# A change to a kernel

A Trainium2 kernel in Tile for eight cores. Each change is traced through the code before it is run; then its result is given, and at the end why.

## The inputs

From the reference program:

~~~python
kernel_name = 'mk_sandwich_d1_jaxref_r4_80e32a'
~~~

The reference program's inputs, by name, type and shape, before any split over the cores:

~~~text
L0_attn_x: bfloat16 [8, 512, 256]
L0_attn_Wq: bfloat16 [256, 256]
L0_attn_bq: bfloat16 [256]
L0_attn_Wk: bfloat16 [256, 256]
L0_attn_bk: bfloat16 [256]
L0_attn_Wv: bfloat16 [256, 256]
L0_attn_bv: bfloat16 [256]
L0_attn_gamma: bfloat16 [1]
L0_ffn_W1: bfloat16 [8, 256, 1024]
L0_ffn_b1: bfloat16 [8, 1024]
L0_ffn_W2: bfloat16 [8, 1024, 256]
L0_ffn_b2: bfloat16 [8, 256]
L0_ffn_gate_W: bfloat16 [256, 8]
L0_ffn_shared_W: bfloat16 [256, 256]
L0_ffn_shared_b: bfloat16 [256]
L0_ffn_gamma: bfloat16 [256]
L0_ffn_beta: bfloat16 [256]
~~~

## The kernel

This version passes the check below. Parts that the changes do not touch are left out, as marked.

~~~python
from contextlib import ExitStack
import concourse.bass as bass
import concourse.tile as tile
from concourse import mybir
from concourse.libnrt import PhysicalAddress, get_dma_mask_from_physical, logical_to_physical_core_id
ACT = mybir.ActivationFunctionType
OP = mybir.AluOpType
AX = mybir.AxisListType
F32 = mybir.dt.float32
BF = mybir.dt.bfloat16
U32 = mybir.dt.uint32
I32 = mybir.dt.int32
F16 = mybir.dt.float16
POOL = mybir.EngineType.Pool
T, D, E, H = 4, 256, 8, 1024
NC = 8
NS = 1024
def input_shard_spec():
    return {"L0_attn_x": (("core_a", "core_b", "hbm"), None, None)}
def kernel(tc: tile.TileContext, ins: dict, outs: list) -> None:
    nc = tc.nc
    out = outs[0]
# ... lines 23 to 31 left out
    ):
        front = ExitStack()
        F = front.enter_context(tc.sbuf_pool(name="front", bufs=1))
        fpsum = ExitStack()
        pools = {1: fpsum.enter_context(tc.psum_pool(name="ps", bufs=7))}
        PW = fpsum.enter_context(tc.psum_pool(name="pw", bufs=1))
        def psum(shape, dt=F32, name="ps"):
            return pools[1].tile(shape, dt, name=name, tag=name)
        def psum2(shape, dt=F32, name="p2"):
            return pools[2].tile(shape, dt, name=name, tag=name)
        def warm(n, prev=None):
            for _ in range(n):
                i = nc.tensor.matmul(wps[:], ones[:], wide[:], start=True, stop=True)
                if prev is not None:
                    after(i, prev)
                prev = i
            return i
        def after(i, j):
            tc.add_manual_dep(i.ins, j.ins.name, mybir.DependencyInfo(mybir.DependencyClass.NoSync, mybir.DependencyReason.DATA),
                              reason="order on one engine")
            return i
        x = P.tile([128, T, D], BF, name="x")
        xr = x_in[0].rearrange("(t p) d -> p t d", p=128)
        wqk = F.tile([128, 4, D], BF, name="wqk")
        wv = F.tile([128, 2, D], BF, name="wv")
        wrow = F.tile([128, 2 * D], BF, name="wrow")
        nc.vector.memset(wrow[:], 0.0)
        gw = P.tile([128, 2, E], BF, name="gw")
        gam = P.tile([128, 1], BF, name="gam")
        vr = P.tile([128, 128], BF, name="vr")
        sw = P.tile([128, 2, D], BF, name="sw")
        b2 = P.tile([128, D], BF, name="b2")
        sb = P.tile([128, D], BF, name="sb")
        fgam = P.tile([128, D], BF, name="fgam")
        fbet = P.tile([128, D], BF, name="fbet")
# ... lines 67 to 75 left out
        w1 = [P.tile([128, 2, H], BF, name=f"w1_{e}") for e in range(E)]
        w2 = [P.tile([128, 8, D], BF, name=f"w2_{e}") for e in range(E)]
        nc.scalar.preload_act_table(ACT.Sqrt)
        ones = P.tile([128, 128], BF, name="ones")
        nc.vector.memset(ones[:], 1.0)
        wide = F.tile([128, 512], BF, name="wide")
        nc.vector.memset(wide[:], 0.0)
        wz = wide[:, 0:128]
        wps = PW.tile([128, 512], F32, name="wps")
        warm(5)
        idb = P.tile([128, 128], BF, name="idb")
# ... lines 87 to 89 left out
        xa = F.tile([128, T, D + 1], BF, name="xa")
        nc.gpsimd.memset(xa[:, :, D:D + 1], 1.0)
        eps5 = P.tile([128, 1], F32, name="eps5")
        nc.vector.memset(eps5[:], 1e-5)
        eps6 = P.tile([128, 1], BF, name="eps6")
        nc.vector.memset(eps6[:], 1e-6)
        srow = F.tile([128, D + 1], BF, name="srow")
        arow = F.tile([128, 2 * D], BF, name="arow")
        drow = F.tile([128, 2 * D], BF, name="drow")
        for row in (srow, arow, drow, b2, sb):
            nc.vector.memset(row[:], 0.0)
        idh = P.tile([128, 128], BF, name="idh")
# ... lines 102 to 112 left out
        tri = P.tile([128, 128], BF, name="tri")
        nc.gpsimd.affine_select(out=tri[:], in_=ones[:], compare_op=OP.is_gt, fill=0.0, base=0,
                                pattern=[[1, 128]], channel_multiplier=-1)
        ioS = P.tile([128, 512], F16, name="ioS")
        nc.gpsimd.iota(ioS[:], pattern=[[1, 512]], base=0, channel_multiplier=0, allow_small_or_imprecise_dtypes=True)
        M = P.tile([128, T, 2, 2], BF, name="M")
        nc.gpsimd.iota(M[:, :, :, 0], pattern=[[0, T * 2]], base=0, channel_multiplier=1, allow_small_or_imprecise_dtypes=True)
        combT = P.tile([128, 512], BF, name="combT")
        nc.gpsimd.memset(combT[:], 0.0)
        X3 = F.tile([128, 512], BF, name="X3")
        U3 = F.tile([128, D], BF, name="U3")
        ugh = F.tile([128, 2, 3, E], BF, name="ugh")
# ... lines 125 to 127 left out
        xs = P.tile([128, T, 2, 512], BF, name="xs")
        nc.gpsimd.memset(xs[:, :, :, 256:512], 0.0)
        ye = [P.tile([128, 2, 512], BF, name=f"ye{i}") for i in range(2)]
        for i in range(2):
            nc.gpsimd.memset(ye[i][:], 0.0)
        io8 = P.tile([128, T, 2, E], F32, name="io8")
        nc.gpsimd.iota(io8[:], pattern=[[0, T], [0, 2], [1, E]], base=0, channel_multiplier=0,
                       allow_small_or_imprecise_dtypes=True)
        manual = ExitStack()
        manual.enter_context(tc.manual_schedule(engines={mybir.EngineType.PE, mybir.EngineType.DVE, mybir.EngineType.Activation}))
        mv = P.tile([128, T, 2], F32, name="mv")
        sts = P.tile([128, T, 6], F32, name="sts")
        for t in range(T + 1):
            if t < T:
                nc.vector.bn_stats(sts[:, t, :], x[:, t, :])
            if t > 0:
                nc.vector.bn_aggr(mv[:, t - 1, :], sts[:, t - 1, :])
        xT = F.tile([128, 2, 512], BF, name="xT")
        W = F.tile([128, 2, 2 * D], BF, name="W")
# ... lines 147 to 152 left out
        for c in range(2):
            tp = psum([128, 512], BF)
            for b in range(4):
                nc.tensor.transpose(tp[:, b * 128:(b + 1) * 128], wqk[:, b, c * 128:(c + 1) * 128], idb[:])
            tps.append(tp)
        nc.scalar.copy(xT[:, 0, :], tps[0][:])
        sd = P.tile([128, T], F32, name="sd")
        nc.scalar.activation(sd[:], mv[:, :, 1], ACT.Sqrt, bias=eps5[:, 0:1])
        for c in range(2):
            nc.scalar.copy(W[:, c, :], tps[2 + c][:])
        warm(2)
        r1 = P.tile([128, T], F32, name="r1")
        nc.vector.reciprocal(r1[:], sd[:])
        for t in range(T):
            nc.vector.tensor_scalar(xa[:, t, 0:D], x[:, t, :], mv[:, t, 0:1], r1[:, t:t + 1], OP.subtract, OP.mult)
        S = F.tile([128, 2, D + 1], BF, name="S")
        sps = [psum([128 if m < 2 else 1, D + 1]) for m in range(3)]
        for t in range(T):
            for m in range(3):
# ... lines 172 to 175 left out
        rm = P.tile([128, 2], F32, name="rm")
# ... lines 177 to 180 left out
        gamf = P.tile([128, 1], F32, name="gamf")
        nc.vector.tensor_copy(gamf[:], gam[:])
        rmh = P.tile([128, 2, 2], BF, name="rmh")
        nc.vector.tensor_copy(rmh[:, 0, :], rm[:])
        nc.vector.tensor_sub(rmh[:, 1, :], rm[:], rmh[:, 0, :])
        wvg = F.tile([128, 2, D + 1], BF, name="wvg")
# ... lines 187 to 201 left out
        cols = P.tile([128, 82], F32, name="cols")
        nc.vector.tensor_copy(cols[:], tp[:, 0:82])
        nc.vector.tensor_scalar_mul(wvg[:, :, D], cols[:, 80:82], gamf[:, 0:1])
        bvb = P.tile([128, 2], BF, name="bvb")
        nc.vector.tensor_copy(bvb[:], cols[:, 80:82])
        A = F.tile([128, 2, 2 * D], BF, name="A")
        Dm = F.tile([128, 2, 2 * D], BF, name="Dm")
        aps = [psum([128, 512]), psum([128, 512]), psum([1, 512])]
        for k in range(2):
            nc.tensor.matmul(aps[2][:], S[:, k, D:D + 1], W[:, k, :], start=k == 0, stop=False)
        nc.tensor.matmul(aps[2][:], srow[:, D:D + 1], wrow[:], start=False, stop=True)
        nc.scalar.copy(arow[0:1, :], aps[2][:])
        ws = P.tile([128, 3], F32, name="ws")
        rh = P.tile([128, 2, 18], BF, name="rh")
        gwc = P.tile([128, 2, 9], F32, name="gwc")
        gm = P.tile([128, E], F32, name="gm")
# ... lines 218 to 223 left out
        for m in range(2):
            for k in range(2):
                nc.tensor.matmul(aps[m][:], S[:, k, m * 128:(m + 1) * 128], W[:, k, :], start=k == 0, stop=False)
            nc.tensor.matmul(aps[m][:], srow[:, m * 128:(m + 1) * 128], wrow[:], start=False, stop=True)
            nc.scalar.copy(A[:, m, :], aps[m][:])
            nc.vector.tensor_mul(Dm[:, m, :], aps[m][:], W[:, m, :])
            if m == 0:
                nc.gpsimd.tensor_mul(drow[0:1, :], arow[0:1, :], wrow[0:1, :])
        warm(1)
        gps = []
        for b in range(2):
            gp = psum([128, D])
            for k in range(2):
                nc.tensor.matmul(gp[:], W[:, k, D + b * 128:D + (b + 1) * 128], A[:, k, 0:D], start=k == 0, stop=False)
            nc.tensor.matmul(gp[:], wrow[:, D + b * 128:D + (b + 1) * 128], arow[:, 0:D], start=False, stop=True)
            gps.append(gp)
        nq = psum([128, 4])
        for c in (2, 3, 0, 1):
            for k in range(2):
                nc.tensor.matmul(nq[:, c:c + 1], Dm[:, k, c * 128:(c + 1) * 128], ones[:, 0:1], start=k == 0, stop=False)
            nc.tensor.matmul(nq[:, c:c + 1], drow[:, c * 128:(c + 1) * 128], ones[:, 0:1], start=False, stop=True)
        s4 = P.tile([128, 4], F32, name="s4")
        nc.scalar.activation(s4[:], nq[:], ACT.Sqrt)
        ik = P.tile([128, 2], F32, name="ik")
        nc.vector.reciprocal(ik[:], s4[:, 2:4])
        Gs = F.tile([128, 2, D], BF, name="Gs")
        nc.scalar.activation(Gs[:, 0, :], gps[0][:], ACT.Identity, scale=ik[:, 0:1])
        nc.vector.tensor_scalar_mul(Gs[:, 1, :], gps[1][:], ik[:, 1:2])
        lp = psum([128, T, 9])
        for t in range(T):
            for c in range(2):
                for q in range(2):
                    nc.tensor.matmul(lp[:, t, :], xT[:, c, t * 128:(t + 1) * 128], rh[:, c, q * 9:q * 9 + 9], start=c == 0 and q == 0, stop=c == 1 and q == 1)
        warm(1)
        ups = []
        for b in range(2):
            up = psum([128, D + 1])
            for j in range(2):
                nc.tensor.matmul(up[:], Gs[:, j, b * 128:(b + 1) * 128], wvg[:, j, :], start=j == 0, stop=j == 1)
            ups.append(up)
        ts = psum([128, 2])
        for b in range(2):
            for j in range(2):
                nc.tensor.matmul(ts[:, b:b + 1], Gs[:, j, b * 128:(b + 1) * 128], ones[:, 0:1], start=j == 0, stop=False)
            nc.tensor.matmul(ts[:, b:b + 1], arow[:, b * 128:(b + 1) * 128], eps6[:], start=False, stop=True)
        bs = psum([128, 1])
        for b in range(2):
            nc.tensor.matmul(bs[:], ones[:], bvb[:, b:b + 1], start=b == 0, stop=b == 1)
        l0 = P.tile([128, T, 9], F32, name="l0")
        nc.vector.tensor_copy(l0[:], lp[:])
        rd = P.tile([128, 2], F32, name="rd")
        nc.vector.scalar_tensor_tensor(rd[:], s4[:, 0:2], float(D), ts[:], OP.mult, OP.add)
        C3 = P.tile([128, T, 2], F32, name="C3")
        nc.vector.tensor_copy(C3[:, :, 0], sd[:])
        nc.vector.reciprocal(rd[:], rd[:])
        UT = F.tile([128, 2, D], BF, name="UT")
        nc.scalar.activation(UT[:, 0, :], ups[0][:, 0:D], ACT.Identity, scale=rd[:, 0:1])
        nc.vector.tensor_scalar_mul(UT[:, 1, :], ups[1][:, 0:D], rd[:, 1:2])
        nc.vector.scalar_tensor_tensor(C3[:, :, 1], sd[:], bs[:, 0:1], l0[:, :, E], OP.mult, OP.add)
        T3 = P.tile([128, 2, 2], F32, name="T3")
        for b in range(2):
            nc.vector.tensor_mul(T3[:, b, 0:1], ups[b][:, D:D + 1], rd[:, b:b + 1])
        nc.vector.scalar_tensor_tensor(T3[:, :, 1], s4[:, 0:2], gamf[:, 0:1], rd[:], OP.mult, OP.mult)
        CR = P.tile([128, T, 2, 3], BF, name="CR")
        UR = P.tile([128, 2, 2, 3], BF, name="UR")
        nc.vector.tensor_copy(CR[:, :, :, 0], C3[:])
        nc.vector.tensor_copy(UR[:, :, :, 0], T3[:])
        nc.vector.tensor_copy(CR[:, :, :, 2], C3[:])
        nc.vector.tensor_sub(CR[:, :, :, 1], C3[:], CR[:, :, :, 0])
        nc.vector.tensor_copy(UR[:, :, :, 1], T3[:])
        nc.vector.tensor_sub(UR[:, :, :, 2], T3[:], UR[:, :, :, 0])
        CRf = CR[:].rearrange("p t i j -> p t (i j)")
        URf = UR[:].rearrange("p b i j -> p b (i j)")
        warm(2)
        U = F.tile([128, 2, D], BF, name="U")
        ups = [psum([128, D], BF) for _ in range(2)]
        for b in range(2):
            for m in range(2):
                nc.tensor.transpose(ups[m][:, b * 128:(b + 1) * 128], UT[:, b, m * 128:(m + 1) * 128], idb[:])
        warm(1)
        nc.scalar.copy(U[:, 0, :], ups[0][:])
        nc.vector.tensor_copy(U[:, 1, :], ups[1][:])
        xtp = psum([6, 512], BF)
        for t in range(T):
            nc.tensor.transpose(xtp[:, t * 128:(t + 1) * 128], CRf[:, t, :], idb[:])
        utp = psum([6, D], BF)
        for b in range(2):
            nc.tensor.transpose(utp[:, b * 128:(b + 1) * 128], URf[:, b, :], idb[:])
        nc.scalar.copy(X3[0:6, :], xtp[:])
        nc.vector.tensor_copy(U3[0:6, :], utp[:])
        sde = P.tile([128, T], F32, name="sde")
        nc.vector.tensor_scalar(sde[:], mv[:, :, 1], 1e-5, 1e-5, OP.add, OP.mult)
        x1 = P.tile([128, T, D], F32, name="x1")
        mvz = P.tile([128, T, 2], F32, name="mvz")
        ug = psum([128, 3, E])
        zs = [psum([128, D]) for t in range(T)]
        for t in range(2):
            nc.tensor.matmul(zs[t][:], idb[:], x[:, t, :], start=True, stop=False)
        for m in range(2):
            for b in range(2):
                for q in range(2):
                    nc.tensor.matmul(ug[:, m, :], UT[:, b, m * 128:(m + 1) * 128], rh[:, b, q * 9:q * 9 + E], start=b == 0 and q == 0, stop=b == 1 and q == 1)
        for b in range(2):
            for q in range(2):
                nc.tensor.matmul(ug[0:6, 2, :], URf[:, b, :], rh[:, b, q * 9:q * 9 + E], start=b == 0 and q == 0, stop=b == 1 and q == 1)
        nc.vector.tensor_copy(ugh[:, 0, 0:2, :], ug[:, 0:2, :])
        nc.vector.tensor_copy(ugh[0:6, 0, 2, :], ug[0:6, 2, :])
        nc.vector.tensor_sub(ugh[:, 1, 0:2, :], ug[:, 0:2, :], ugh[:, 0, 0:2, :])
        nc.vector.tensor_sub(ugh[0:6, 1, 2, :], ug[0:6, 2, :], ugh[0:6, 0, 2, :])
        for t in range(T):
            zp = zs[t]
            if t >= 2:
                nc.tensor.matmul(zp[:], idb[:], x[:, t, :], start=True, stop=False)
            for k in range(2):
                nc.tensor.matmul(zp[:], xT[:, k, t * 128:(t + 1) * 128], U[:, k, :], start=False, stop=False)
            nc.tensor.matmul(zp[:], X3[:, t * 128:(t + 1) * 128], U3[:], start=False, stop=True)
            st = R.tile([128, 6], F32, name="st")
            nc.vector.bn_stats(st[:], zp[:])
            nc.vector.bn_aggr(mvz[:, t, :], st[:])
        vz = P.tile([128, T], F32, name="vz")
        nc.vector.tensor_add(vz[:], mvz[:, :, 1], sde[:])
        sdz = P.tile([128, T], F32, name="sdz")
        nc.scalar.activation(sdz[:], vz[:], ACT.Sqrt)
        la = psum([128, T, E])
        for t in range(T):
            for q in range(2):
                for k in range(2):
                    nc.tensor.matmul(la[:, t, :], xT[:, k, t * 128:(t + 1) * 128], ugh[:, q, k, :], start=q == 0 and k == 0, stop=False)
                nc.tensor.matmul(la[:, t, :], X3[:, t * 128:(t + 1) * 128], ugh[:, q, 2, :], start=False, stop=q == 1)
        warm(6)
        rz = P.tile([128, T], F32, name="rz")
        nc.vector.reciprocal(rz[:], sdz[:])
        mx = P.tile([128, T, 8], F32, name="mx")
        ix = P.tile([128, T, 8], U32, name="ix")
        v2 = P.tile([128, T], F32, name="v2")
        xb = P.tile([128, T], F32, name="xb")
        qs = P.tile([128, T], F32, name="qs")
        m2 = P.tile([128, T], F32, name="m2")
        m2q = P.tile([128, T], F32, name="m2q")
        lg = P.tile([128, T, E], F32, name="lg")
        for t in range(T):
            nc.vector.scalar_tensor_tensor(x1[:, t, :], zs[t][:], rz[:, t:t + 1], x[:, t, :], OP.mult, OP.add)
            sq = P.tile([128, D], BF, name=f"sq{t}")
            nc.scalar.activation(sq[:], x1[:, t, :], ACT.Square, accum_out=qs[:, t:t + 1])
            for _ in range(4):
                nc.tensor.matmul(wps[:, 0:D], ones[:], sq[:], start=True, stop=True)
            if t == 0:
                nc.vector.tensor_mul(xb[:], mvz[:, :, 0], rz[:])
                nc.vector.tensor_add(lg[:], la[:], l0[:, :, 0:E])
                nc.vector.tensor_add(m2[:], mv[:, :, 0], xb[:])
                nc.vector.tensor_tensor(lg[:], lg[:], rz[:].unsqueeze(2).broadcast_to([128, T, E]), OP.mult)
                nc.vector.tensor_mul(m2q[:], m2[:], m2[:])
            if t == 1:
                nc.vector.tensor_add(lg[:], lg[:], l0[:, :, 0:E])
            if t == 2:
                for u in range(T):
                    nc.vector.max(mx[:, u, :], lg[:, u, :])
        for t in range(T):
            nc.vector.max_index(ix[:, t, :], mx[:, t, :], lg[:, t, :])
        x1c = P.tile([128, T, D], F32, name="x1c")
        for t in range(T):
            nc.gpsimd.tensor_scalar(x1c[:, t, :], x1[:, t, :], xb[:, t:t + 1], None, OP.subtract)
        nc.vector.scalar_tensor_tensor(v2[:], qs[:], 1.0 / D, m2q[:], OP.mult, OP.subtract)
        sd2 = P.tile([128, T], F32, name="sd2")
        nc.scalar.activation(sd2[:], v2[:], ACT.Sqrt, bias=eps5[:, 0:1])
        ixf = P.tile([128, T, 2], F32, name="ixf")
        nc.vector.tensor_copy(ixf[:], ix[:, :, 0:2])
        r2 = P.tile([128, T], F32, name="r2")
        nc.vector.reciprocal(r2[:], sd2[:])
        nb2 = P.tile([128, T], F32, name="nb2")
        nc.vector.scalar_tensor_tensor(nb2[:], m2[:], -1.0, r2[:], OP.mult, OP.mult)
        x2 = P.tile([128, T, D], BF, name="x2")
        for t in range(2):
            nc.scalar.activation(x2[:, t, :], x1[:, t, :], ACT.Identity, bias=nb2[:, t:t + 1], scale=r2[:, t:t + 1])
        nc.scalar.preload_act_table_set("gelu_and_others")
        oh = P.tile([128, T, 2, E], F32, name="oh")
        nc.vector.tensor_tensor(oh[:], io8[:], ixf[:].unsqueeze(3).broadcast_to([128, T, 2, E]), OP.is_equal)
        mask = P.tile([128, T, E], BF, name="mask")
        nc.vector.tensor_add(mask[:], oh[:, :, 0, :], oh[:, :, 1, :])
        pp = psum([128, T, E])
        nc.tensor.matmul(pp[:], tri[:], mask[:], start=True, stop=False)
        ltk = P.tile([128, T, 2, E], BF, name="ltk")
        nc.vector.tensor_tensor(ltk[:], io8[:], ixf[:].unsqueeze(3).broadcast_to([128, T, 2, E]), OP.is_gt)
        lt = P.tile([128, T, E], BF, name="lt")
        dl = P.tile([128, T], F32, name="dl")
        nc.vector.tensor_sub(dl[:], mx[:, :, 0], mx[:, :, 1])
        nc.vector.tensor_add(lt[:], ltk[:, :, 0, :], ltk[:, :, 1, :])
        nc.vector.tensor_mul(dl[:], dl[:], r2[:])
        nc.tensor.matmul(pp[:], ones[:], lt[:], start=False, stop=True)
        for t in (2, 3):
            nc.vector.tensor_scalar(x2[:, t, :], x1[:, t, :], m2[:, t:t + 1], r2[:, t:t + 1], OP.subtract, OP.mult)
        no_ = psum([128, T, E])
        nc.tensor.matmul(no_[:], ones[:], lt[:], start=True, stop=True)
        nd = psum([128, T + 1, E])
        nc.tensor.matmul(nd[:, 0, :], wz, mask[:, 0, :], start=True, stop=True)
        for t in range(1, T + 1):
            for u in range(t):
                nc.tensor.matmul(nd[:, t, :], ones[:], mask[:, u, :], start=u == 0, stop=u == t - 1)
        warm(4)
        pm = P.tile([128, T, 2, E], F32, name="pm")
        nc.vector.tensor_tensor(pm[:], oh[:], pp[:].unsqueeze(2).broadcast_to([128, T, 2, E]), OP.mult)
        offs = P.tile([1, E], I32, name="offs")
        nc.vector.tensor_scalar(offs[:], nd[0:1, T, :], 1.0, None, OP.max)
        pos = P.tile([128, T, 2], F32, name="pos")
        nc.vector.reduce_sum(pos[:], pm[:], axis=AX.X)
        ofo = P.tile([1, E, 2, T], I32, name="ofo")
# ... lines 430 to 434 left out
        def ld(ap, es, lo, hi):
            return nc.values_load_multi_w_load_instructions(ap, engines=es, min_val=lo, max_val=hi,
                                                            skip_runtime_bounds_check_because=why)[1]
        nn = {}
        vals = {}
        def load_extents(k, d=1):
            if d == 1:
                vals[k] = ld(offs[0:1, :], [ety[k]], 1, 512)
            regs = [engs[k].shape_register((d - 1) * E + i) for i in range(E)]
            for g in (0, 4):
                engs[k].move_shape(regs[g:g + 4], [[(1, v)] if d == 1 else [(1, v), (512, 2)] for v in vals[k][g:g + 4]])
            nn[k, d] = regs
        def sh(ap, k, e, d=1):
            return ap.shape_from_register(nn[k, d][e])
# ... lines 449 to 454 left out
        L = stack.enter_context(tc.sbuf_pool(name="late", bufs=1))
        every = [L.tile([128, NC, D], BF, name=f"every{t}") for t in range(T)]
        CT = P.tile([128, T, 2, 128], BF, name="CT")
        cc = stack.enter_context(tc.collective(replica_groups=[list(range(NC))], shared_outs=[ev[:] for ev in every], sems=T))
        def aux(shape, dt=F32):
            return pools[3].tile(shape, dt, name="aux", tag="aux")
        yT = [P.tile([128, 2, 512], BF, name=f"yT{t}") for t in range(T)]
        Ps = [[P.tile([128, 256], BF, name=f"Ps{t}{i}") for i in range(2)] for t in range(T)]
        xe = [P.tile([128, 2, 512], BF, name=f"xe{i}") for i in range(4)]
        hTs = [P.tile([128, 8, 512], BF, name=f"hT{i}") for i in range(2)]
        def fill(n):
            wp_ = psum([128, 512])
            for _ in range(n):
                nc.tensor.matmul(wp_[:], ones[:], ioS[:].bitcast(BF), start=True, stop=True)
        for t in range(T):
            for i in range(2):
                (nc.gpsimd if t == 3 and i else nc.vector).tensor_scalar(Ps[t][i][:], ioS[:, 0:256], pos[:, t, i:i + 1], None, OP.is_equal)
        P3 = P.tile([128, 256], BF, name="P3")
        nc.vector.tensor_add(P3[:], Ps[3][0][:], Ps[3][1][:])
        load_extents("pe")
        load_extents("act")
        th = P.tile([128, T], F32, name="th")
        nc.scalar.activation(th[:], dl[:], ACT.Tanh, scale=0.5)
        oo = {}
        def load_offsets(e):
            oo[e] = ld(ofo[0:1, e, :, :].rearrange("p a t -> p (a t)"), [ety["dve"]], 0, 384)
        def at(ap, e, a, t):
            return ap[:, :, 0:128] if (e, t)[a] == 0 else ap[:, :, bass.ds(oo[e][a * T + t], 128)]
        def gather(e):
            load_offsets(e)
            for t in range(T):
                nc.vector.tensor_copy(at(xe[e % 4], e, 1, t), at(xs[:, t, :, :], e, 0, t))
        load_offsets(0)
        for t in range(T):
            gp = psum([128, 2, 256])
            for k in range(2):
                sel = [P3] if t == 3 else Ps[t]
                for i, q in enumerate(sel):
                    nc.tensor.matmul(gp[:, k, :], x2[:, t, k * 128:(k + 1) * 128], q[:], start=i == 0, stop=i == len(sel) - 1)
            nc.vector.tensor_copy(at(xe[0], 0, 1, t), gp[:, :, 0:128])
            nc.scalar.copy(xs[:, t, :, 0:256], gp[:])
        def pack1(e, t):
            nc.vector.tensor_copy(at(yT[t], e, 0, t), at(ye[e % 2], e, 1, t))
        def pack(e):
            for t in range(T):
                pack1(e, t)
        def stage1(e, c):
            hp = psum([128, 512])
            for k in range(2):
                nc.tensor.matmul(sh(hp[:], "pe", e), w1[e][:, k, c * 128:(c + 1) * 128], sh(xe[e % 4][:, k, :], "pe", e), start=k == 0, stop=k == 1)
            nc.scalar.activation(sh(hTs[e % 2][:, c, :], "act", e), sh(hp[:], "act", e), ACT.Gelu, bias=cols[:, e * 8 + c:e * 8 + c + 1])
        yp = {}
        def stage2(e, c):
            if c == 0:
                yp[e] = psum2([128, 2, 512])
            for d in range(2):
                nc.tensor.matmul(sh(yp[e][:, d, :], "pe", e), w2[e][:, c, d * 128:(d + 1) * 128], sh(hTs[e % 2][:, c, :], "pe", e), start=c == 0, stop=c == 7)
            if c == 7:
                nc.vector.tensor_copy(sh(ye[e % 2][:], "dve", e, 2), sh(yp.pop(e)[:], "dve", e, 2))
                if e < E - 1:
                    pack(e)
# ... lines 516 to 518 left out
        wk = P.tile([128, T, 2], F32, name="wk")
# ... lines 520 to 522 left out
        cm = P.tile([128, T, 2, E], F32, name="cm")
        nc.gpsimd.tensor_tensor(cm[:], oh[:], wk[:].unsqueeze(3).broadcast_to([128, T, 2, E]), OP.mult)
        comb = P.tile([128, T, E], BF, name="comb")
        nc.gpsimd.tensor_add(comb[:], cm[:, :, 0, :], cm[:, :, 1, :])
        gsh = P.tile([128, T, D], BF, name="gsh")
        x2T = P.tile([128, 2, 512], BF, name="x2T")
        km = P.tile([128, T, 2, 2], F32, name="km")
        def slots():
            kp = aux([128, T, 2, 2])
            for t in range(T):
                for h in range(2):
                    for i in range(2):
                        nc.tensor.matmul(kp[:, t, h, :], Ps[t][i][:, h * 128:(h + 1) * 128], M[:, t, i, :], start=i == 0, stop=i == 1)
            nc.vector.tensor_copy(km[:], kp[:])
            for t in range(T):
                for h in range(2):
                    nc.gpsimd.tensor_scalar(CT[:, t, h, :], ioS[:, 0:128], km[:, t, h, 0:1], km[:, t, h, 1:2], OP.is_equal, OP.mult)
        def shared(h):
            sp = aux([128, 2, D])
            for i in range(2):
                t = h * 2 + i
                for c in range(2):
                    nc.tensor.matmul(sp[:, i, :], x2T[:, c, t * 128:(t + 1) * 128], sw[:, c, :], start=c == 0, stop=False)
                nc.tensor.matmul(sp[:, i, :], ones[:], sb[:], start=False, stop=True)
            nc.scalar.activation(gsh[:, h * 2:h * 2 + 2, :], sp[:], ACT.Gelu)
        def flip(c):
            tp = aux([128, 512], BF)
            for t in range(T):
                nc.tensor.transpose(tp[:, t * 128:(t + 1) * 128], x2[:, t, c * 128:(c + 1) * 128], idb[:])
            nc.vector.tensor_copy(x2T[:, c, :], tp[:])
        def flip_comb():
            tp = aux([E, 512], BF)
            for t in range(T):
                nc.tensor.transpose(tp[:, t * 128:(t + 1) * 128], comb[:, t, :], idb[:])
            nc.vector.tensor_copy(combT[0:E, :], tp[:])
        LAG = 3
        extra = {14: slots, 18: lambda: flip(0), 21: lambda: flip(1), 26: lambda: shared(0), 34: lambda: shared(1), 42: flip_comb}
# ... lines 560 to 573 left out
        ys = P.tile([128, T, 2, D], BF, name="ys")
        accs = [pa.tile([128, D], F32, name="acc", tag="acc") for t in range(T)]
# ... lines 576 to 578 left out
        o = P.tile([128, T, D], BF, name="o")
        f = P.tile([128, T, D], BF, name="f")
        outr = out.rearrange("r (t p) d -> t p r d", p=128)
        mvs = P.tile([128, 2, T, 2], F32, name="mvs")
        sds = P.tile([128, 2, T], F32, name="sds")
        rs = P.tile([128, 2, T], F32, name="rs")
        nbs = P.tile([128, 2, T], F32, name="nbs")
        sts2 = P.tile([128, 2, T, 6], F32, name="sts2")
        tps2 = {}
        class tail:
            def pk(t):
                pack1(E - 1, t)
            def un(t):
                tps2[t] = tp = pt.tile([128, 2, D], BF, name="tp", tag="tp")
                for h in range(2):
                    for d in range(2):
                        nc.tensor.transpose(tp[:, h, d * 128:(d + 1) * 128], yT[t][:, d, h * 128:(h + 1) * 128], idb[:])
            def cp(t):
                if t == 1:
                    nc.vector.tensor_copy(ys[:, t, :, :], tps2[t][:])
                else:
                    nc.scalar.copy(ys[:, t, :, :], tps2[t][:])
            def cb(t):
                for h in range(2):
                    nc.tensor.matmul(accs[t][:], CT[:, t, h, :], ys[:, t, h, :], start=False, stop=h == 1)
            def bn0(t):
                nc.vector.bn_stats(sts2[:, 0, t, :], accs[t][:])
            def bn1(t):
                nc.vector.bn_stats(sts2[:, 1, t, :], f[:, t, :])
            def ag0(t, n=0):
                nc.vector.bn_aggr(mvs[:, n, t, :], sts2[:, n, t, :])
            def rt0(t, n=0):
                nc.scalar.activation(sds[:, n, t:t + 1], mvs[:, n, t, 1:2], ACT.Sqrt, bias=eps5[:, 0:1])
            def inv0(t, n=0):
                nc.vector.reciprocal(rs[:, n, t:t + 1], sds[:, n, t:t + 1])
            def nb0(t, n=0):
                nc.vector.scalar_tensor_tensor(nbs[:, n, t:t + 1], mvs[:, n, t, 0:1], -1.0, rs[:, n, t:t + 1], OP.mult, OP.mult)
            def nrm(t):
                if t == 3:
                    nc.vector.tensor_scalar(f[:, t, :], accs[t][:], mvs[:, 0, t, 0:1], rs[:, 0, t:t + 1], OP.subtract, OP.mult)
                else:
                    nc.scalar.activation(f[:, t, :], accs[t][:], ACT.Identity, bias=nbs[:, 0, t:t + 1], scale=rs[:, 0, t:t + 1])
            def mul(t):
                (nc.gpsimd if t in (1, 2) else nc.vector).tensor_mul(f[:, t, :], f[:, t, :], fgam[:])
            def add(t):
                (nc.gpsimd if t == 1 else nc.vector).tensor_add(f[:, t, :], f[:, t, :], fbet[:])
            def ag1(t):
                tail.ag0(t, 1)
            def rt1(t):
                tail.rt0(t, 1)
            def inv1(t):
                tail.inv0(t, 1)
            def nb1(t):
                tail.nb0(t, 1)
            def last(t):
                if t < 2:
                    nc.scalar.activation(f[:, t, :], f[:, t, :], ACT.Identity, bias=nbs[:, 1, t:t + 1], scale=rs[:, 1, t:t + 1])
                else:
                    nc.vector.tensor_scalar(f[:, t, :], f[:, t, :], mvs[:, 1, t, 0:1], rs[:, 1, t:t + 1], OP.subtract, OP.mult)
            def fin(t):
                (nc.vector if t == 3 else nc.gpsimd).tensor_add(o[:, t, :], f[:, t, :], x1c[:, t, :])
# ... lines 640 to 668 left out
~~~

## The check

Each version is built for the chip and then run in the instruction-level simulator with its race detector on. The run must end, and the outputs must be finite and agree with the reference within bounds. A version can fail by a data race, a semaphore race, a deadlock, NaN or inf, wrong values, a read of memory that it has not written, or a refusal by the build. The simulator fills memory that was never written with NaN and refuses most reads of bytes that still belong to an earlier tile. Tile gives a tile its slot at its first write; tiles of one tag take their slots in the order in which the code first writes them, while other ready work may be reordered; a deadlock over slots is found when the kernel is built.

## Change 1, to the kernel above

~~~diff
--- before.py
+++ after.py
@@ -137,11 +137,26 @@
         manual.enter_context(tc.manual_schedule(engines={mybir.EngineType.PE, mybir.EngineType.DVE, mybir.EngineType.Activation}))
         mv = P.tile([128, T, 2], F32, name="mv")
         sts = P.tile([128, T, 6], F32, name="sts")
-        for t in range(T + 1):
-            if t < T:
-                nc.vector.bn_stats(sts[:, t, :], x[:, t, :])
-            if t > 0:
-                nc.vector.bn_aggr(mv[:, t - 1, :], sts[:, t - 1, :])
+        sd = P.tile([128, T], F32, name="sd")
+        r1 = P.tile([128, T], F32, name="r1")
+        def norm1(t):
+            nc.vector.tensor_scalar(xa[:, t, 0:D], x[:, t, :], mv[:, t, 0:1], r1[:, t:t + 1], OP.subtract, OP.mult)
+        for t in range(2):
+            nc.vector.bn_stats(sts[:, t, :], x[:, t, :])
+        for t in range(2):
+            nc.vector.bn_aggr(mv[:, t, :], sts[:, t, :])
+        nc.scalar.activation(sd[:, 0:2], mv[:, 0:2, 1], ACT.Sqrt, bias=eps5[:, 0:1])
+        nc.vector.bn_stats(sts[:, 2, :], x[:, 2, :])
+        nc.vector.reciprocal(r1[:, 0:2], sd[:, 0:2])
+        nc.vector.bn_stats(sts[:, 3, :], x[:, 3, :])
+        for t in (2, 3):
+            nc.vector.bn_aggr(mv[:, t, :], sts[:, t, :])
+        nc.scalar.activation(sd[:, 2:4], mv[:, 2:4, 1], ACT.Sqrt, bias=eps5[:, 0:1])
+        norm1(0)
+        norm1(1)
+        nc.vector.reciprocal(r1[:, 2:4], sd[:, 2:4])
+        norm1(2)
+        norm1(3)
         xT = F.tile([128, 2, 512], BF, name="xT")
         W = F.tile([128, 2, 2 * D], BF, name="W")
         tps = []
@@ -156,15 +171,8 @@
                 nc.tensor.transpose(tp[:, b * 128:(b + 1) * 128], wqk[:, b, c * 128:(c + 1) * 128], idb[:])
             tps.append(tp)
         nc.scalar.copy(xT[:, 0, :], tps[0][:])
-        sd = P.tile([128, T], F32, name="sd")
-        nc.scalar.activation(sd[:], mv[:, :, 1], ACT.Sqrt, bias=eps5[:, 0:1])
         for c in range(2):
             nc.scalar.copy(W[:, c, :], tps[2 + c][:])
-        warm(2)
-        r1 = P.tile([128, T], F32, name="r1")
-        nc.vector.reciprocal(r1[:], sd[:])
-        for t in range(T):
-            nc.vector.tensor_scalar(xa[:, t, 0:D], x[:, t, :], mv[:, t, 0:1], r1[:, t:t + 1], OP.subtract, OP.mult)
         S = F.tile([128, 2, D + 1], BF, name="S")
         sps = [psum([128 if m < 2 else 1, D + 1]) for m in range(3)]
         for t in range(T):
@@ -204,7 +212,7 @@
         nc.vector.tensor_scalar_mul(wvg[:, :, D], cols[:, 80:82], gamf[:, 0:1])
         bvb = P.tile([128, 2], BF, name="bvb")
         nc.vector.tensor_copy(bvb[:], cols[:, 80:82])
-        A = F.tile([128, 2, 2 * D], BF, name="A")
+        A = F.tile([128, 2, D], BF, name="A")
         Dm = F.tile([128, 2, 2 * D], BF, name="Dm")
         aps = [psum([128, 512]), psum([128, 512]), psum([1, 512])]
         for k in range(2):
@@ -225,100 +233,114 @@
             for k in range(2):
                 nc.tensor.matmul(aps[m][:], S[:, k, m * 128:(m + 1) * 128], W[:, k, :], start=k == 0, stop=False)
             nc.tensor.matmul(aps[m][:], srow[:, m * 128:(m + 1) * 128], wrow[:], start=False, stop=True)
-            nc.scalar.copy(A[:, m, :], aps[m][:])
-            nc.vector.tensor_mul(Dm[:, m, :], aps[m][:], W[:, m, :])
+            nc.scalar.copy(A[:, m, :], aps[m][:, 0:D])
+            nc.vector.tensor_mul(Dm[:, m, D:], aps[m][:, D:], W[:, m, D:])
             if m == 0:
                 nc.gpsimd.tensor_mul(drow[0:1, :], arow[0:1, :], wrow[0:1, :])
-        warm(1)
+        s4 = P.tile([128, 4], F32, name="s4")
+        ik = P.tile([128, 2], F32, name="ik")
+        def squares(nq, c0):
+            for i in range(2):
+                c = slice((c0 + i) * 128, (c0 + i) * 128 + 128)
+                for k in range(2):
+                    nc.tensor.matmul(nq[:, i:i + 1], Dm[:, k, c], ones[:, 0:1], start=k == 0, stop=False)
+                nc.tensor.matmul(nq[:, i:i + 1], drow[:, c], ones[:, 0:1], start=False, stop=True)
+            nc.scalar.activation(s4[:, c0:c0 + 2], nq[:], ACT.Sqrt)
+        nqk = psum([128, 2])
+        squares(nqk, 2)
+        nc.vector.reciprocal(ik[:], s4[:, 2:4])
+        for m in range(2):
+            nc.vector.tensor_mul(Dm[:, m, 0:D], aps[m][:, 0:D], W[:, m, 0:D])
         gps = []
         for b in range(2):
             gp = psum([128, D])
             for k in range(2):
-                nc.tensor.matmul(gp[:], W[:, k, D + b * 128:D + (b + 1) * 128], A[:, k, 0:D], start=k == 0, stop=False)
+                nc.tensor.matmul(gp[:], W[:, k, D + b * 128:D + (b + 1) * 128], A[:, k, :], start=k == 0, stop=False)
             nc.tensor.matmul(gp[:], wrow[:, D + b * 128:D + (b + 1) * 128], arow[:, 0:D], start=False, stop=True)
             gps.append(gp)
-        nq = psum([128, 4])
-        for c in (2, 3, 0, 1):
-            for k in range(2):
-                nc.tensor.matmul(nq[:, c:c + 1], Dm[:, k, c * 128:(c + 1) * 128], ones[:, 0:1], start=k == 0, stop=False)
-            nc.tensor.matmul(nq[:, c:c + 1], drow[:, c * 128:(c + 1) * 128], ones[:, 0:1], start=False, stop=True)
-        s4 = P.tile([128, 4], F32, name="s4")
-        nc.scalar.activation(s4[:], nq[:], ACT.Sqrt)
-        ik = P.tile([128, 2], F32, name="ik")
-        nc.vector.reciprocal(ik[:], s4[:, 2:4])
         Gs = F.tile([128, 2, D], BF, name="Gs")
         nc.scalar.activation(Gs[:, 0, :], gps[0][:], ACT.Identity, scale=ik[:, 0:1])
         nc.vector.tensor_scalar_mul(Gs[:, 1, :], gps[1][:], ik[:, 1:2])
+        nqq = psum([128, 2])
+        squares(nqq, 0)
         lp = psum([128, T, 9])
         for t in range(T):
             for c in range(2):
                 for q in range(2):
                     nc.tensor.matmul(lp[:, t, :], xT[:, c, t * 128:(t + 1) * 128], rh[:, c, q * 9:q * 9 + 9], start=c == 0 and q == 0, stop=c == 1 and q == 1)
-        warm(1)
+        bs = psum([128, 1])
+        for b in range(2):
+            nc.tensor.matmul(bs[:], ones[:], bvb[:, b:b + 1], start=b == 0, stop=b == 1)
+        l0 = P.tile([128, T, 9], F32, name="l0")
+        nc.vector.tensor_copy(l0[:], lp[:])
+        C3 = P.tile([128, T, 2], F32, name="C3")
+        nc.vector.tensor_copy(C3[:, :, 0], sd[:])
+        nc.vector.scalar_tensor_tensor(C3[:, :, 1], sd[:], bs[:, 0:1], l0[:, :, E], OP.mult, OP.add)
+        CR = P.tile([128, T, 2, 3], BF, name="CR")
+        nc.vector.tensor_copy(CR[:, :, :, 0], C3[:])
+        nc.vector.tensor_copy(CR[:, :, :, 2], C3[:])
+        nc.vector.tensor_sub(CR[:, :, :, 1], C3[:], CR[:, :, :, 0])
+        CRf = CR[:].rearrange("p t i j -> p t (i j)")
+        ts = psum([128, 2])
+        for b in range(2):
+            for j in range(2):
+                nc.tensor.matmul(ts[:, b:b + 1], Gs[:, j, b * 128:(b + 1) * 128], ones[:, 0:1], start=j == 0, stop=False)
+            nc.tensor.matmul(ts[:, b:b + 1], arow[:, b * 128:(b + 1) * 128], eps6[:], start=False, stop=True)
         ups = []
         for b in range(2):
             up = psum([128, D + 1])
             for j in range(2):
                 nc.tensor.matmul(up[:], Gs[:, j, b * 128:(b + 1) * 128], wvg[:, j, :], start=j == 0, stop=j == 1)
             ups.append(up)
-        ts = psum([128, 2])
-        for b in range(2):
-            for j in range(2):
-                nc.tensor.matmul(ts[:, b:b + 1], Gs[:, j, b * 128:(b + 1) * 128], ones[:, 0:1], start=j == 0, stop=False)
-            nc.tensor.matmul(ts[:, b:b + 1], arow[:, b * 128:(b + 1) * 128], eps6[:], start=False, stop=True)
-        bs = psum([128, 1])
-        for b in range(2):
-            nc.tensor.matmul(bs[:], ones[:], bvb[:, b:b + 1], start=b == 0, stop=b == 1)
-        l0 = P.tile([128, T, 9], F32, name="l0")
-        nc.vector.tensor_copy(l0[:], lp[:])
         rd = P.tile([128, 2], F32, name="rd")
         nc.vector.scalar_tensor_tensor(rd[:], s4[:, 0:2], float(D), ts[:], OP.mult, OP.add)
-        C3 = P.tile([128, T, 2], F32, name="C3")
-        nc.vector.tensor_copy(C3[:, :, 0], sd[:])
         nc.vector.reciprocal(rd[:], rd[:])
+        xtp = psum([6, 512], BF)
+        for t in range(T):
+            nc.tensor.transpose(xtp[:, t * 128:(t + 1) * 128], CRf[:, t, :], idb[:])
+        T3 = P.tile([128, 2, 2], F32, name="T3")
+        nc.vector.scalar_tensor_tensor(T3[:, :, 1], s4[:, 0:2], gamf[:, 0:1], rd[:], OP.mult, OP.mult)
         UT = F.tile([128, 2, D], BF, name="UT")
         nc.scalar.activation(UT[:, 0, :], ups[0][:, 0:D], ACT.Identity, scale=rd[:, 0:1])
         nc.vector.tensor_scalar_mul(UT[:, 1, :], ups[1][:, 0:D], rd[:, 1:2])
-        nc.vector.scalar_tensor_tensor(C3[:, :, 1], sd[:], bs[:, 0:1], l0[:, :, E], OP.mult, OP.add)
-        T3 = P.tile([128, 2, 2], F32, name="T3")
+        nc.scalar.copy(X3[0:6, :], xtp[:])
         for b in range(2):
             nc.vector.tensor_mul(T3[:, b, 0:1], ups[b][:, D:D + 1], rd[:, b:b + 1])
-        nc.vector.scalar_tensor_tensor(T3[:, :, 1], s4[:, 0:2], gamf[:, 0:1], rd[:], OP.mult, OP.mult)
-        CR = P.tile([128, T, 2, 3], BF, name="CR")
         UR = P.tile([128, 2, 2, 3], BF, name="UR")
-        nc.vector.tensor_copy(CR[:, :, :, 0], C3[:])
         nc.vector.tensor_copy(UR[:, :, :, 0], T3[:])
-        nc.vector.tensor_copy(CR[:, :, :, 2], C3[:])
-        nc.vector.tensor_sub(CR[:, :, :, 1], C3[:], CR[:, :, :, 0])
         nc.vector.tensor_copy(UR[:, :, :, 1], T3[:])
         nc.vector.tensor_sub(UR[:, :, :, 2], T3[:], UR[:, :, :, 0])
-        CRf = CR[:].rearrange("p t i j -> p t (i j)")
         URf = UR[:].rearrange("p b i j -> p b (i j)")
-        warm(2)
+        warm(1)
         U = F.tile([128, 2, D], BF, name="U")
         ups = [psum([128, D], BF) for _ in range(2)]
-        for b in range(2):
-            for m in range(2):
+        for m in range(2):
+            for b in range(2):
                 nc.tensor.transpose(ups[m][:, b * 128:(b + 1) * 128], UT[:, b, m * 128:(m + 1) * 128], idb[:])
-        warm(1)
-        nc.scalar.copy(U[:, 0, :], ups[0][:])
-        nc.vector.tensor_copy(U[:, 1, :], ups[1][:])
-        xtp = psum([6, 512], BF)
-        for t in range(T):
-            nc.tensor.transpose(xtp[:, t * 128:(t + 1) * 128], CRf[:, t, :], idb[:])
+        nc.vector.tensor_copy(U[:, 0, :], ups[0][:])
+        nc.scalar.copy(U[:, 1, :], ups[1][:])
         utp = psum([6, D], BF)
         for b in range(2):
             nc.tensor.transpose(utp[:, b * 128:(b + 1) * 128], URf[:, b, :], idb[:])
-        nc.scalar.copy(X3[0:6, :], xtp[:])
         nc.vector.tensor_copy(U3[0:6, :], utp[:])
         sde = P.tile([128, T], F32, name="sde")
         nc.vector.tensor_scalar(sde[:], mv[:, :, 1], 1e-5, 1e-5, OP.add, OP.mult)
         x1 = P.tile([128, T, D], F32, name="x1")
         mvz = P.tile([128, T, 2], F32, name="mvz")
+        vz = P.tile([128, T], F32, name="vz")
+        sdz = P.tile([128, T], F32, name="sdz")
+        rz = P.tile([128, T], F32, name="rz")
+        mx = P.tile([128, T, 8], F32, name="mx")
+        ix = P.tile([128, T, 8], U32, name="ix")
+        v2 = P.tile([128, T], F32, name="v2")
+        zs = [psum([128, D]) for t in range(T)]
+        for t in range(T):
+            nc.tensor.matmul(zs[t][:], idb[:], x[:, t, :], start=True, stop=False)
+        for t in range(T):
+            for k in range(2):
+                nc.tensor.matmul(zs[t][:], xT[:, k, t * 128:(t + 1) * 128], U[:, k, :], start=False, stop=False)
+            nc.tensor.matmul(zs[t][:], X3[:, t * 128:(t + 1) * 128], U3[:], start=False, stop=True)
         ug = psum([128, 3, E])
-        zs = [psum([128, D]) for t in range(T)]
-        for t in range(2):
-            nc.tensor.matmul(zs[t][:], idb[:], x[:, t, :], start=True, stop=False)
         for m in range(2):
             for b in range(2):
                 for q in range(2):
@@ -326,24 +348,25 @@
         for b in range(2):
             for q in range(2):
                 nc.tensor.matmul(ug[0:6, 2, :], URf[:, b, :], rh[:, b, q * 9:q * 9 + E], start=b == 0 and q == 0, stop=b == 1 and q == 1)
+        stz = P.tile([128, T, 6], F32, name="stz")
+        A0, B0 = slice(0, 2), slice(2, 4)
+        def rootz(h):
+            nc.vector.tensor_add(vz[:, h], mvz[:, h, 1], sde[:, h])
+            nc.scalar.activation(sdz[:, h], vz[:, h], ACT.Sqrt)
+        nc.vector.bn_stats(stz[:, 0, :], zs[0][:])
+        nc.vector.bn_stats(stz[:, 1, :], zs[1][:])
+        nc.vector.bn_aggr(mvz[:, 0, :], stz[:, 0, :])
+        nc.vector.bn_aggr(mvz[:, 1, :], stz[:, 1, :])
+        nc.vector.bn_stats(stz[:, 2, :], zs[2][:])
+        rootz(A0)
         nc.vector.tensor_copy(ugh[:, 0, 0:2, :], ug[:, 0:2, :])
         nc.vector.tensor_copy(ugh[0:6, 0, 2, :], ug[0:6, 2, :])
         nc.vector.tensor_sub(ugh[:, 1, 0:2, :], ug[:, 0:2, :], ugh[:, 0, 0:2, :])
         nc.vector.tensor_sub(ugh[0:6, 1, 2, :], ug[0:6, 2, :], ugh[0:6, 0, 2, :])
-        for t in range(T):
-            zp = zs[t]
-            if t >= 2:
-                nc.tensor.matmul(zp[:], idb[:], x[:, t, :], start=True, stop=False)
-            for k in range(2):
-                nc.tensor.matmul(zp[:], xT[:, k, t * 128:(t + 1) * 128], U[:, k, :], start=False, stop=False)
-            nc.tensor.matmul(zp[:], X3[:, t * 128:(t + 1) * 128], U3[:], start=False, stop=True)
-            st = R.tile([128, 6], F32, name="st")
-            nc.vector.bn_stats(st[:], zp[:])
-            nc.vector.bn_aggr(mvz[:, t, :], st[:])
-        vz = P.tile([128, T], F32, name="vz")
-        nc.vector.tensor_add(vz[:], mvz[:, :, 1], sde[:])
-        sdz = P.tile([128, T], F32, name="sdz")
-        nc.scalar.activation(sdz[:], vz[:], ACT.Sqrt)
+        nc.vector.bn_stats(stz[:, 3, :], zs[3][:])
+        nc.vector.bn_aggr(mvz[:, 2, :], stz[:, 2, :])
+        nc.vector.reciprocal(rz[:, A0], sdz[:, A0])
+        nc.vector.bn_aggr(mvz[:, 3, :], stz[:, 3, :])
         la = psum([128, T, E])
         for t in range(T):
             for q in range(2):
@@ -351,35 +374,33 @@
                     nc.tensor.matmul(la[:, t, :], xT[:, k, t * 128:(t + 1) * 128], ugh[:, q, k, :], start=q == 0 and k == 0, stop=False)
                 nc.tensor.matmul(la[:, t, :], X3[:, t * 128:(t + 1) * 128], ugh[:, q, 2, :], start=False, stop=q == 1)
         warm(6)
-        rz = P.tile([128, T], F32, name="rz")
-        nc.vector.reciprocal(rz[:], sdz[:])
-        mx = P.tile([128, T, 8], F32, name="mx")
-        ix = P.tile([128, T, 8], U32, name="ix")
-        v2 = P.tile([128, T], F32, name="v2")
         xb = P.tile([128, T], F32, name="xb")
         qs = P.tile([128, T], F32, name="qs")
         m2 = P.tile([128, T], F32, name="m2")
         m2q = P.tile([128, T], F32, name="m2q")
         lg = P.tile([128, T, E], F32, name="lg")
-        for t in range(T):
+        def residual(t):
             nc.vector.scalar_tensor_tensor(x1[:, t, :], zs[t][:], rz[:, t:t + 1], x[:, t, :], OP.mult, OP.add)
             sq = P.tile([128, D], BF, name=f"sq{t}")
             nc.scalar.activation(sq[:], x1[:, t, :], ACT.Square, accum_out=qs[:, t:t + 1])
             for _ in range(4):
                 nc.tensor.matmul(wps[:, 0:D], ones[:], sq[:], start=True, stop=True)
-            if t == 0:
-                nc.vector.tensor_mul(xb[:], mvz[:, :, 0], rz[:])
-                nc.vector.tensor_add(lg[:], la[:], l0[:, :, 0:E])
-                nc.vector.tensor_add(m2[:], mv[:, :, 0], xb[:])
-                nc.vector.tensor_tensor(lg[:], lg[:], rz[:].unsqueeze(2).broadcast_to([128, T, E]), OP.mult)
-                nc.vector.tensor_mul(m2q[:], m2[:], m2[:])
-            if t == 1:
-                nc.vector.tensor_add(lg[:], lg[:], l0[:, :, 0:E])
-            if t == 2:
-                for u in range(T):
-                    nc.vector.max(mx[:, u, :], lg[:, u, :])
+        residual(0)
+        rootz(B0)
+        residual(1)
+        nc.vector.tensor_add(lg[:], la[:], l0[:, :, 0:E])
+        nc.vector.reciprocal(rz[:, B0], sdz[:, B0])
+        residual(2)
+        nc.vector.tensor_tensor(lg[:], lg[:], rz[:].unsqueeze(2).broadcast_to([128, T, E]), OP.mult)
+        nc.vector.tensor_mul(xb[:], mvz[:, :, 0], rz[:])
+        residual(3)
+        nc.vector.tensor_add(lg[:], lg[:], l0[:, :, 0:E])
+        nc.vector.tensor_add(m2[:], mv[:, :, 0], xb[:])
+        for t in range(T):
+            nc.vector.max(mx[:, t, :], lg[:, t, :])
         for t in range(T):
             nc.vector.max_index(ix[:, t, :], mx[:, t, :], lg[:, t, :])
+        nc.vector.tensor_mul(m2q[:], m2[:], m2[:])
         x1c = P.tile([128, T, D], F32, name="x1c")
         for t in range(T):
             nc.gpsimd.tensor_scalar(x1c[:, t, :], x1[:, t, :], xb[:, t:t + 1], None, OP.subtract)
@@ -388,30 +409,31 @@
         nc.scalar.activation(sd2[:], v2[:], ACT.Sqrt, bias=eps5[:, 0:1])
         ixf = P.tile([128, T, 2], F32, name="ixf")
         nc.vector.tensor_copy(ixf[:], ix[:, :, 0:2])
+        dl = P.tile([128, T], F32, name="dl")
+        nc.vector.tensor_sub(dl[:], mx[:, :, 0], mx[:, :, 1])
+        oh = P.tile([128, T, 2, E], F32, name="oh")
+        nc.vector.tensor_tensor(oh[:], io8[:], ixf[:].unsqueeze(3).broadcast_to([128, T, 2, E]), OP.is_equal)
+        ltk = P.tile([128, T, 2, E], BF, name="ltk")
+        nc.vector.tensor_tensor(ltk[:], io8[:], ixf[:].unsqueeze(3).broadcast_to([128, T, 2, E]), OP.is_gt)
+        mask = P.tile([128, T, E], BF, name="mask")
+        nc.vector.tensor_add(mask[:], oh[:, :, 0, :], oh[:, :, 1, :])
         r2 = P.tile([128, T], F32, name="r2")
         nc.vector.reciprocal(r2[:], sd2[:])
+        lt = P.tile([128, T, E], BF, name="lt")
+        nc.vector.tensor_add(lt[:], ltk[:, :, 0, :], ltk[:, :, 1, :])
         nb2 = P.tile([128, T], F32, name="nb2")
         nc.vector.scalar_tensor_tensor(nb2[:], m2[:], -1.0, r2[:], OP.mult, OP.mult)
         x2 = P.tile([128, T, D], BF, name="x2")
         for t in range(2):
             nc.scalar.activation(x2[:, t, :], x1[:, t, :], ACT.Identity, bias=nb2[:, t:t + 1], scale=r2[:, t:t + 1])
         nc.scalar.preload_act_table_set("gelu_and_others")
-        oh = P.tile([128, T, 2, E], F32, name="oh")
-        nc.vector.tensor_tensor(oh[:], io8[:], ixf[:].unsqueeze(3).broadcast_to([128, T, 2, E]), OP.is_equal)
-        mask = P.tile([128, T, E], BF, name="mask")
-        nc.vector.tensor_add(mask[:], oh[:, :, 0, :], oh[:, :, 1, :])
         pp = psum([128, T, E])
         nc.tensor.matmul(pp[:], tri[:], mask[:], start=True, stop=False)
-        ltk = P.tile([128, T, 2, E], BF, name="ltk")
-        nc.vector.tensor_tensor(ltk[:], io8[:], ixf[:].unsqueeze(3).broadcast_to([128, T, 2, E]), OP.is_gt)
-        lt = P.tile([128, T, E], BF, name="lt")
-        dl = P.tile([128, T], F32, name="dl")
-        nc.vector.tensor_sub(dl[:], mx[:, :, 0], mx[:, :, 1])
-        nc.vector.tensor_add(lt[:], ltk[:, :, 0, :], ltk[:, :, 1, :])
+        nc.tensor.matmul(pp[:], ones[:], lt[:], start=False, stop=True)
+        def norm2(t):
+            nc.vector.tensor_scalar(x2[:, t, :], x1[:, t, :], m2[:, t:t + 1], r2[:, t:t + 1], OP.subtract, OP.mult)
+        norm2(2)
         nc.vector.tensor_mul(dl[:], dl[:], r2[:])
-        nc.tensor.matmul(pp[:], ones[:], lt[:], start=False, stop=True)
-        for t in (2, 3):
-            nc.vector.tensor_scalar(x2[:, t, :], x1[:, t, :], m2[:, t:t + 1], r2[:, t:t + 1], OP.subtract, OP.mult)
         no_ = psum([128, T, E])
         nc.tensor.matmul(no_[:], ones[:], lt[:], start=True, stop=True)
         nd = psum([128, T + 1, E])
@@ -466,11 +488,7 @@
             wp_ = psum([128, 512])
             for _ in range(n):
                 nc.tensor.matmul(wp_[:], ones[:], ioS[:].bitcast(BF), start=True, stop=True)
-        for t in range(T):
-            for i in range(2):
-                (nc.gpsimd if t == 3 and i else nc.vector).tensor_scalar(Ps[t][i][:], ioS[:, 0:256], pos[:, t, i:i + 1], None, OP.is_equal)
         P3 = P.tile([128, 256], BF, name="P3")
-        nc.vector.tensor_add(P3[:], Ps[3][0][:], Ps[3][1][:])
         load_extents("pe")
         load_extents("act")
         th = P.tile([128, T], F32, name="th")
@@ -484,15 +502,35 @@
             load_offsets(e)
             for t in range(T):
                 nc.vector.tensor_copy(at(xe[e % 4], e, 1, t), at(xs[:, t, :, :], e, 0, t))
-        load_offsets(0)
-        for t in range(T):
-            gp = psum([128, 2, 256])
+        gps = []
+        def fetch(t):
+            gp = (aux if t == 3 else psum)([128, 2, 256])
+            gps.append(gp)
             for k in range(2):
                 sel = [P3] if t == 3 else Ps[t]
                 for i, q in enumerate(sel):
                     nc.tensor.matmul(gp[:, k, :], x2[:, t, k * 128:(k + 1) * 128], q[:], start=i == 0, stop=i == len(sel) - 1)
-            nc.vector.tensor_copy(at(xe[0], 0, 1, t), gp[:, :, 0:128])
-            nc.scalar.copy(xs[:, t, :, 0:256], gp[:])
+        def select(eng, t, i):
+            eng.tensor_scalar(Ps[t][i][:], ioS[:, 0:256], pos[:, t, i:i + 1], None, OP.is_equal)
+        def first(t):
+            nc.vector.tensor_copy(at(xe[0], 0, 1, t), gps[t][:, :, 0:128])
+            nc.scalar.copy(xs[:, t, :, 0:256], gps[t][:])
+        select(nc.gpsimd, 3, 1)
+        for t in range(2):
+            for i in range(2):
+                select(nc.vector, t, i)
+            fetch(t)
+        norm2(3)
+        select(nc.vector, 2, 0)
+        select(nc.vector, 2, 1)
+        fetch(2)
+        load_offsets(0)
+        first(0)
+        select(nc.vector, 3, 0)
+        nc.vector.tensor_add(P3[:], Ps[3][0][:], Ps[3][1][:])
+        fetch(3)
+        for t in range(1, T):
+            first(t)
         def pack1(e, t):
             nc.vector.tensor_copy(at(yT[t], e, 0, t), at(ye[e % 2], e, 1, t))
         def pack(e):
@@ -556,7 +594,7 @@
                 nc.tensor.transpose(tp[:, t * 128:(t + 1) * 128], comb[:, t, :], idb[:])
             nc.vector.tensor_copy(combT[0:E, :], tp[:])
         LAG = 3
-        extra = {14: slots, 18: lambda: flip(0), 21: lambda: flip(1), 26: lambda: shared(0), 34: lambda: shared(1), 42: flip_comb}
+        extra = {15: slots, 23: lambda: flip(0), 31: lambda: flip(1), 39: lambda: shared(0), 47: lambda: shared(1), 55: flip_comb}
         for g in range(64 + LAG):
             if g < 64:
                 stage1(g // 8, g % 8)
~~~

### Trace

1. Inventory, in diff order.
 - Stats: `sd` and `r1` are produced in halves; `norm1` is moved before the transposes; one `warm(2)` is dropped.
 - `A` shrinks to `[128, 2, D]`; `Dm` is written in two halves. `nq` becomes `nqk` and `nqq` (tag `ps`), with `s4` in halves.
 - `bs`, `C3`, `CR` and `xtp` come earlier, `ts` goes ahead of `ups`, and the `U` copies swap engines.
 - All four `zs` are opened before `ug`. `stz` replaces the rotating `st`; `rootz` handles `vz` and `sdz` in halves, and `rz` follows in halves.
 - `residual(t)` is a function, with the logits work interleaved. `dl`, `oh`, `ltk`, `mask` and `lt` move up; `norm2(3)` moves down.
 - `Ps` selection is interleaved with `fetch`; `fetch(3)` uses `aux`. The `extra` keys become 15, 23, 31, 39, 47 and 55.

2. Stats. DVE runs stats 0 and 1, aggr 0 and 1, stats 2, the reciprocal of `sd[:, 0:2]`, stats 3, aggr 2 and 3, `norm1(0)`, `norm1(1)`, the reciprocal of `sd[:, 2:4]`, `norm1(2)`, `norm1(3)`. ACT runs two Sqrts, each reading only `mv` columns already aggregated. Could DVE and ACT wait on each other? The first Sqrt needs aggr 0 and 1, which precede the first reciprocal on DVE; the second needs aggr 2 and 3, which precede the second reciprocal. There is no cycle. `eps5` has its memset above, and `xa` column D is a separate gpsimd memset.

3. Semaphores for these same-engine and cross-engine chains come from the framework's tile tracking. The Trainium skill's Vector page warns that the drain alone does not make a DVE read-after-write safe, so the tracking has to cover it. No new access here bypasses a tile AP.

4. `A` halved. Its printed reader is `A[:, k, :]` as moving operand into `gp[:]` of width 256, formerly `A[:, k, 0:D]`. Nothing reads columns 256 to 511. The unseen lines 218 to 223 precede the write of `A`, so they are not its consumers.

5. `Dm` halves. `Dm[:, m, D:]` covers columns 256 to 511. `squares(nqk, 2)` takes slices 256:384 and 384:512, so only written bytes are read. `Dm[:, m, 0:D]` is written after `ik` and read by `squares(nqq, 0)` at 0:128 and 128:256. `drow` is the gpsimd product over its full row 0, with memset elsewhere. Each `nq[:, i:i+1]` group finishes its three matmuls before the next start. By the skill's PSUM page a start clears has-written bits for the bank, not data, so column 0 survives.

6. Is `s4` complete when used? `ik` reads 2:4, written by the first Sqrt. `rd` and `T3[:, :, 1]` read 0:2, written by the second, which is issued earlier in the code. This holds.

7. Slots of tag `ps`, 7 buffers, in first-write order: aps2 1, aps0 2, aps1 3, nqk 4, gp0 5, gp1 6, nqq 7, lp 8, bs 9, ts 10, up0 11, up1 12, xtp 13, U0 14, U1 15, utp 16, zs0 to zs3 17 to 20, ug 21, la 22, pp 23, no_ 24, nd 25. It is enough that no tile n's last reader depends on something behind tile n+7's first write.
 - lp after aps2: read by the `arow` copy, already past.
 - bs after aps0, ts after aps1: the last readers are the `Dm[:, m, 0:D]` multiplies, which DVE issues behind the reciprocal into `ik`, hence behind nqk. Both are earlier on PE.
 - up0 after nqk, up1 after gp0, xtp after gp1: the Sqrt and the two `Gs` writes, all needing earlier PE work.
 - U0 after nqq, U1 after lp, utp after bs: the Sqrt, `l0`, and `C3[:, :, 1]`. On DVE these last two precede `rd`.

8. Continuing: zs0 after ts (`rd`); zs1 after up0 (`UT[:, 0]` and the T3 multiply); zs2 after up1; zs3 after xtp (`X3` copy on ACT, behind `UT[:, 0]` only); ug after U0 (DVE copy); la after U1 (ACT copy); pp after utp; no_ after zs0 and nd after zs1, by `residual(0)` and `residual(1)`. Those need `rz` and no PE work after pp. No cycle exists.

9. New ordering of `X3`, `U3` and `CR`. `CRf` transposes follow all three writes of `CR`. `X3[0:6]` is written by ACT before any `zs` matmul uses it; `U3[0:6]` by DVE before them too. The memsets of the other rows lie in left-out lines, unchanged. `T3[:, :, 1]` and then both `T3[:, b, 0:1]` are written before `UR` copies all of `T3`.

10. `zs` and `ug`. Four groups stay open together; do they clear one another's bits? Each `[128, 256]` fp32 tile has its own padded bank, so no start reaches another group. `ug` is read only in `[:, 0:2]` and `[0:6, 2]`, which the matmuls write.

11. Root halves. `rootz(A0)` uses `mvz` 0 and 1, aggregated just above. `residual(0)` and `residual(1)` use `rz` 0 and 1. `rootz(B0)` follows aggr 2 and 3; `rz[:, B0]` precedes `residual(2)`. The full-width `lg *= rz` and `xb = mvz * rz` follow it as well. `lg` remains `(la + l0) * rz + l0`. `max` follows the last add; `m2q` follows `m2` and precedes `v2`. `x1c` on gpsimd follows `xb`.

12. Routing. `mask` and `lt` are complete before `pp`'s two matmuls. `dl` is the difference of maxima, then times `r2`, before `th`. Arithmetic is unchanged.

13. Gather. DVE: Ps[0], Ps[1], `norm2(3)`, Ps[2], offsets, `first(0)`, Ps[3][0], `P3`, then `first(1..3)`. PE: fetch 0 to 3. `fetch(3)` needs `x2[:, 3]` and `P3`, both issued ahead of it; `Ps[3][1]` comes from gpsimd, issued first. Writes into `xe[0]` at dynamic offsets keep order t = 0, 1, 2, 3, so overwritten tails come out as before. With even two `psum` slots, `fetch(2)` waits on `first(0)` and `xs` copy 0, neither needing `fetch(2)`.

14. `aux` for `[128, 2, 256]` fp32 is 2048 bytes, one bank, the same as `shared`'s `sp`. Its readers are `first(3)`, before any later `aux` tile. Where `pools[3]` is assigned is in left-out lines (449 to 454 or later), so an assignment after this point is a small residual risk.

15. `extra`: all keys are below 67; flips at 23 and 31 precede `shared` at 39 and 47; `flip_comb` at 55 precedes the printed tail. The loop body's remainder is left out.

16. Space: `stz` adds 96 bytes per partition and `A` gives back 1024.

17. Weighing: no certain fault appears. The riskiest new access is `fetch(3)` into `aux` reading the late `x2[:, 3]`, closed by `norm2(3)` and `nc.vector.tensor_add(P3[:], ...)` issued before `fetch(3)`. The forecast is a pass, with the unseen pool setup as the chief doubt.

Verdict before the run: it passes the check (chance of passing: 86 in 100).

### Result

The version passed the check.

## Why change 1 passed

A near version read memory that it had not written, or went out of bounds:

~~~text
concourse.bass_interp.WorkerFailure: Worker process crashed during simulation: 1 (exit code 1), 2 (exit code 1), 3 (exit code 1), 4 (exit code 1), 5 (exit code 1), 6 (exit code 1), 7 (exit code 1), 8 (exit code 1)
Worker 1 raised RuntimeError: Attempt to read data for sbuf tensor Ps00_688 (id: 128) accessed memory that's uninitialized
(The other workers' errors are in this exception's `raised`, and on stderr.)
~~~

From that version to this one:

~~~diff
--- before.py
+++ after.py
@@ -504,5 +504,5 @@
                 nc.vector.tensor_copy(at(xe[e % 4], e, 1, t), at(xs[:, t, :, :], e, 0, t))
         gps = []
-        for t in range(T):
+        def fetch(t):
             gp = (aux if t == 3 else psum)([128, 2, 256])
             gps.append(gp)
@@ -520,11 +520,14 @@
             for i in range(2):
                 select(nc.vector, t, i)
+            fetch(t)
         norm2(3)
         select(nc.vector, 2, 0)
         select(nc.vector, 2, 1)
+        fetch(2)
         load_offsets(0)
         first(0)
         select(nc.vector, 3, 0)
         nc.vector.tensor_add(P3[:], Ps[3][0][:], Ps[3][1][:])
+        fetch(3)
         for t in range(1, T):
             first(t)
~~~

The easiest place to break was the gather into `gp`. Its matmuls read `q[:]` from `Ps[t]`, or `P3` for t = 3, and the selection was rearranged around them. The deciding rule is that a read issued in the code ahead of a tile's first write has no writer to wait for; Tile orders the conflicting accesses to a tile as the code writes them. The code and the message show this.

The near version issued all four gathers in `for t in range(T):`, above every `select`. Its first matmul read `Ps[0][0]` with no earlier write, which is the message's "sbuf tensor Ps00_688" accessed uninitialized. The differing lines turn the loop into `def fetch(t):` and place each call after its writers. `fetch(t)` follows the two selects for t = 0 and 1. `fetch(2)` follows both selects of `Ps[2]`. `fetch(3)` follows the `P3` add and, through `norm2(3)` issued earlier, the last part of `x2`. Each matmul therefore has a producer to wait for.

The original kernel was protected the same way: all selects and the `P3` add stood before its gather loop.

On a chip. No chip run of this version is shown, and a pass in the simulator leaves that open.

The trace in hindsight. Step 13 decided it: it sets out the DVE selections and closes `fetch(3)` by `P3` and `norm2(3)`. It lists the selects for t = 0 to 2 but does not tie each to its own `fetch`, and the near version failed at the first, `Ps00`. Recounted: 64 + 3 = 67 trips, 96 bytes for `stz`, 1024 given back by `A`, 2048 for the `aux` tile, and the slot chain 1 to 25 all hold. Steps 9, 14 and 15 rested partly on left-out lines, and step 13 assumed at least two slots. The pass settles for the simulator the doubt over `pools[3]` being ready before `fetch(3)`.

To carry over. When a loop that selects and then consumes is split into helper functions, check for each index that the call consuming a tile comes after the call that first writes it, since Tile adds no wait for a write issued later.
